# Four-layer graph neural network over 64 graphs of 128 nodes

A Trainium2 kernel in raw Bass, and a series of changes to it. Each change is traced through the code, then its result is given.

The kernel keeps `X`, `ADJT`, `NAT` and `BT` for all 64 graphs in SBUF and runs three loops: layers 0 and 1's projections, layer 1's pairwise part, and layers 2 and 3. The first and last loops take `ROUNDS` = 8 rounds of `SLOTS` = 2 chunks with four graphs each, and chunk slot c owns the four PSUM banks `bank(c, 0)` to `bank(c, 3)`. The pairwise loop handles 1024 groups of eight units: VectorE fills a four-slot ring `HID`, the tensor engine's `product` writes two PSUM banks per group, ScalarE and VectorE split the result into `ZH` and `ZL`, GpSimd makes the weights, and `weighted_sum` reduces them. Each engine runs its own instruction stream, and counting semaphores whose thresholds are computed from the round, slot or group number order the engines against each other.

## The inputs

The reference program's inputs, by name, type and shape:

~~~text
x: float32 [64, 128, 128]
adj: float32 [64, 128, 128]
nodemask: bool [64, 128]
L0_gnn_W: float32 [128, 128]
L0_gnn_b: float32 [128]
L1_gnn_W1: float32 [256, 128]
L1_gnn_b1: float32 [128]
L1_gnn_W2: float32 [128, 128]
L1_gnn_b2: float32 [128]
L1_gnn_gamma: float32 [128]
L1_gnn_beta: float32 [128]
L2_gnn_theta: float32 [128, 128]
L2_gnn_bias: float32 [128]
L3_gnn_W1: float32 [128, 128]
L3_gnn_b1: float32 [128]
L3_gnn_W2: float32 [128, 128]
L3_gnn_b2: float32 [128]
L3_gnn_eps: float32 [1]
~~~

## The kernel

This version passes the check below.

~~~python
from contextlib import ExitStack
import concourse.bass as bass
from concourse import mybir
F32 = mybir.dt.float32
BF16 = mybir.dt.bfloat16
F16 = mybir.dt.float16
U8 = mybir.dt.uint8
ALU = mybir.AluOpType
ACT = mybir.ActivationFunctionType
AX = mybir.AxisListType
P = 128
GRAPHS = 64
EPS = 1e-5
NB = 4
CW = NB * P
SLOTS = 2
ROUNDS = GRAPHS // (NB * SLOTS)
CHUNKS = GRAPHS // NB
UG = 8
GW = UG * P
GROUPS = GRAPHS * P // UG
RING = 4
ITERS = GROUPS // RING
GPG = P // UG
QUAD = 4
QUADS = P // QUAD
PARTS = 3
DVE_UNITS = 1
ACT_UNITS = UG - DVE_UNITS
SZ = 64.0
SW = 64.0
def gnn_stack(nc, x, adj, nodemask, w0, b0, w1, b1, w2, b2, gamma, beta, theta, bias2,
              w31, b31, w32, b32, eps3, out):
    a_scratch = nc.dram_tensor("a_scratch", [GRAPHS, PARTS, P, P], BF16, kind="Internal").ap()
    with ExitStack() as ctx:
        def sb(name, shape, dt=F32):
            return ctx.enter_context(nc.sbuf_tensor(name, shape, dt))
        def sem(name):
            return ctx.enter_context(nc.semaphore(name))
        X = sb("X", [P, GRAPHS * P])
        ADJT = sb("ADJT", [P, GRAPHS * P])
        NAT = sb("NAT", [P, GRAPHS * P])
        BT = sb("BT", [P, GRAPHS * P])
        S = sb("S", [P, GRAPHS])
        DINV = sb("DINV", [P, GRAPHS])
        DSQ = sb("DSQ", [P, GRAPHS])
        MASK = sb("MASK", [P, GRAPHS])
        W0 = sb("W0", [P, P]); W1A = sb("W1A", [P, P]); W1B = sb("W1B", [P, P]); W2 = sb("W2", [P, P])
        W2C = sb("W2C", [P, P])
        NW2C = sb("NW2C", [P, P])
        TH = sb("TH", [P, P]); W31 = sb("W31", [P, P]); W32 = sb("W32", [P, P])
        B0R = sb("B0R", [P, P]); B2R = sb("B2R", [P, P]); BETAR = sb("BETAR", [P, P])
        BIAS2R = sb("BIAS2R", [P, P]); B32R = sb("B32R", [P, P])
        B2C = sb("B2C", [P, P])
        B1 = sb("B1", [P, 1]); NB1 = sb("NB1", [P, 1]); B31 = sb("B31", [P, 1])
        GAM = sb("GAM", [P, 1]); E3 = sb("E3", [P, 1]); E3P1 = sb("E3P1", [P, 1]); EPSC = sb("EPSC", [P, 1])
        MEANS = sb("MEANS", [P, 4])
        IDENT = sb("IDENT", [P, P])
        GAMS = sb("GAMS", [P, 1])
        DIAGE = sb("DIAGE", [P, P])
        NHALF = sb("NHALF", [P, UG])
        MRAW = sb("MRAW", [GRAPHS, P], U8); MROW = sb("MROW", [GRAPHS, P])
        SEL = sb("SEL", [P, QUADS, P], BF16)
        def slots(name, shape, dt=F32):
            return [sb(f"{name}{c}", shape, dt) for c in range(SLOTS)]
        ADJ = slots("ADJ", [P, NB, P])
        H = slots("H", [P, NB, P])
        TT = slots("TT", [P, NB, P])
        T1 = slots("T1", [P, NB, P])
        AF = slots("AF", [P, NB, P])
        APART = slots("APART", [P, NB, PARTS, P], BF16)
        ST = slots("ST", [P, NB, 6]); MV = slots("MV", [P, NB, 2])
        SD = slots("SD", [P, NB]); RS = slots("RS", [P, NB]); NM = slots("NM", [P, NB])
        RSD = slots("RSD", [P, NB]); NMD = slots("NMD", [P, NB])
        HID = sb("HID", [P, RING, UG, P])
        AROWS = sb("AROWS", [P, 2, QUAD * P], BF16)
        ZH = sb("ZH", [P, RING, UG, P], F16)
        ZL = sb("ZL", [P, RING, UG, P], F16)
        JUNK = [t[:].rearrange("p b l -> p (b l)").bitcast(BF16).rearrange("p (u l) -> p u l", l=P) for t in AF]
        STZ = sb("STZ", [P, RING, DVE_UNITS, 6])
        VAR = sb("VAR", [P, RING, UG, 2])
        VE = sb("VE", [P, RING, UG]); RSTD = sb("RSTD", [P, RING, UG]); W32F = sb("W32F", [P, RING, UG])
        W16 = sb("W16", [P, RING, UG, 2], F16)
        PS = ctx.enter_context(nc.psum_tensor("PS", [P, 8, 512], F32))
        def bank(c, k):
            return PS[:, 4 * c + k, :].rearrange("p (b l) -> p b l", b=NB)
        def chunk(t, n):
            return t[:, bass.ds(n * CW, CW)].rearrange("p (b l) -> p b l", b=NB)
        def graph_at(base):
            if isinstance(base, int):
                return base * RING // GPG
            return nc.s_assert_within(base >> 2, 0, GRAPHS - 1,
                                      skip_runtime_bounds_check_because="base is below ITERS")
        def rows4(t):
            return t[:, :].rearrange("p (o l) -> p o l", o=1).broadcast_to([P, NB, P])
        def cols4(t, n):
            return t[:, bass.ds(n * NB, NB)].rearrange("p (b o) -> p b o", o=1).broadcast_to([P, NB, P])
        weights_in = sem("weights_in"); passed = sem("passed")
        const_step = sem("const_step"); pool_const = sem("pool_const"); ident_ready = sem("ident_ready")
        setup_step = sem("setup_step"); setup_done = sem("setup_done")
        mask_turned = sem("mask_turned")
        loaded = [sem(f"loaded{c}") for c in range(SLOTS)]
        reloaded = [sem(f"reloaded{c}") for c in range(SLOTS)]
        a_stored = [sem(f"a_stored{c}") for c in range(SLOTS)]
        out_stored = [sem(f"out_stored{c}") for c in range(SLOTS)]
        class Norm:
            def __init__(self, n):
                self.stats, self.var, self.std, self.rstd, self.scale, self.scaled, self.h = (
                    sem(f"ln{n}_{s}") for s in ("stats", "var", "std", "rstd", "scale", "scaled", "h"))
        ln = [Norm(n) for n in range(4)]
        adj_turned = sem("adj_turned"); adjt_kept = sem("adjt_kept"); rowsum = sem("rowsum")
        l0_agg = sem("l0_agg"); l0_agg_copied = sem("l0_agg_copied"); l0_out = sem("l0_out")
        l0_biased = sem("l0_biased"); x1_ready = sem("x1_ready")
        h_turned = sem("h_turned"); h_turned_copied = sem("h_turned_copied")
        ab_ready = sem("ab_ready"); na_kept = sem("na_kept"); b_kept = sem("b_kept")
        a_prod = sem("a_prod"); a_full = sem("a_full"); a_part0 = sem("a_part0")
        a_rest = sem("a_rest"); a_part1 = sem("a_part1"); a_part2 = sem("a_part2")
        rows_in = sem("rows_in"); hid_ready = sem("hid_ready"); z_ready = sem("z_ready")
        zl_ready = sem("zl_ready")
        act_used = sem("act_used")
        bn_done = sem("bn_done"); var_ready = sem("var_ready")
        weight_step = sem("weight_step"); weight_ready = sem("weight_ready")
        ring_free = sem("ring_free"); u_free = sem("u_free")
        deg_ready = sem("deg_ready"); deg_root = sem("deg_root"); dinv_ready = sem("dinv_ready")
        beta_prod = sem("beta_prod"); beta_added = sem("beta_added"); u_scaled = sem("u_scaled"); u_turned = sem("u_turned")
        x2_ready = sem("x2_ready"); bias_added = sem("bias_added")
        l2_agg = sem("l2_agg"); l2_agg_copied = sem("l2_agg_copied"); l2_out = sem("l2_out")
        l2_normed = sem("l2_normed"); x3_ready = sem("x3_ready")
        l3_agg = sem("l3_agg"); l3_agg_copied = sem("l3_agg_copied"); l3_mid = sem("l3_mid")
        l3_relu = sem("l3_relu"); l3_out = sem("l3_out"); l3_biased = sem("l3_biased")
        l3_masked = sem("l3_masked"); x4_ready = sem("x4_ready")
        WEIGHT_LOADS = 17
        def wait_apart(eng, semaphore, count):
            eng.wait_ge(semaphore, count)
            eng.sem_inc(passed, 1)
        block = ctx.enter_context(nc.Block())
        @block.sync
        def _(sp):
            def column(v):
                return v.rearrange("(p o) -> p o", o=1)
            def everywhere(v):
                return v.rearrange("(o l) -> o l", o=1).broadcast_to([P, P])
            def load(n, c):
                sp.dma_start(chunk(X, n), x[bass.ds(n * NB, NB)].rearrange("b n f -> n b f")).then_inc(loaded[c], 16)
                sp.dma_start(ADJ[c][:], adj[bass.ds(n * NB, NB)].rearrange("b n f -> n b f")).then_inc(loaded[c], 16)
            def store_a(n, c):
                sp.wait_ge(a_part2, n + 1)
                sp.dma_start(a_scratch[bass.ds(n * NB, NB)].rearrange("b t i l -> i (b t) l"),
                             APART[c][:].rearrange("p b t l -> p (b t) l")).then_inc(a_stored[c], 16)
            for c in range(SLOTS):
                load(c, c)
                sp.sem_inc(a_stored[c], 16)
            for dst, src in ((W0, w0), (W1A, w1[0:P]), (W1B, w1[P:2 * P]), (W2, w2), (TH, theta),
                             (W31, w31), (W32, w32), (B0R, everywhere(b0)), (B2R, everywhere(b2)),
                             (BETAR, everywhere(beta)), (BIAS2R, everywhere(bias2)), (B32R, everywhere(b32)),
                             (B1, column(b1)), (B31, column(b31)), (GAM, column(gamma)),
                             (E3, eps3.rearrange("(o l) -> o l", o=1).broadcast_to([P, 1])), (MRAW, nodemask)):
                sp.dma_start(dst[:], src).then_inc(weights_in, 16)
            with sp.Fori(1, ROUNDS) as r:
                for c in range(SLOTS):
                    sp.wait_ge(adj_turned, r * SLOTS + (c + 1 - SLOTS))
                    sp.wait_ge(rowsum, r * SLOTS + (c + 1 - SLOTS))
                    load(r * SLOTS + c, c)
                for c in range(SLOTS):
                    store_a((r - 1) * SLOTS + c, c)
            for c in range(SLOTS):
                store_a((ROUNDS - 1) * SLOTS + c, c)
            for c in range(SLOTS):
                sp.wait_ge(a_stored[c], 16 * (ROUNDS + 1))
            def load_rows(b, slot):
                sp.dma_start(AROWS[0:PARTS * QUADS, slot, :],
                             a_scratch[b].rearrange("t (q s) l -> (t q) (s l)", s=QUAD)).then_inc(rows_in, 16)
            load_rows(0, 0)
            sp.wait_ge(rows_in, 16)
            load_rows(1, 1)
            with sp.Fori(1, GRAPHS // 2) as t:
                for k in range(2):
                    sp.wait_ge(rows_in, t * 32 + 16 * k)
                    sp.wait_ge(z_ready, t * (4 * GPG) + 2 * GPG * (k - 1))
                    load_rows(t * 2 + k, k)
            def reload(n, c):
                sp.dma_start(ADJ[c][:], adj[bass.ds(n * NB, NB)].rearrange("b n f -> n b f")).then_inc(reloaded[c], 16)
            def store_out(n, c):
                sp.wait_ge(x4_ready, n + 1)
                sp.dma_start(out[bass.ds(n * NB, NB)].rearrange("b n f -> n b f"), chunk(X, n)).then_inc(out_stored[c], 16)
            for c in range(SLOTS):
                reload(c, c)
            with sp.Fori(1, ROUNDS) as r:
                for c in range(SLOTS):
                    sp.wait_ge(l3_agg, r * SLOTS + (c + 1 - SLOTS))
                    reload(r * SLOTS + c, c)
                for c in range(SLOTS):
                    store_out((r - 1) * SLOTS + c, c)
            for c in range(SLOTS):
                store_out((ROUNDS - 1) * SLOTS + c, c)
            for c in range(SLOTS):
                sp.wait_ge(out_stored[c], 16 * ROUNDS)
        @block.gpsimd
        def _(pool):
            nc.gpsimd.memset(IDENT[:], 0.0).then_inc(const_step, 1)
            nc.gpsimd.memset(SEL[:], 0.0).then_inc(const_step, 1)
            nc.gpsimd.memset(AROWS[:], 0.0).then_inc(pool_const, 1)
            nc.gpsimd.memset(NHALF[:], -0.5).then_inc(pool_const, 1)
            nc.gpsimd.memset(EPSC[:], EPS).then_inc(pool_const, 1)
            pool.wait_ge(const_step, 2)
            nc.gpsimd.affine_select(out=IDENT[:], in_=IDENT[:], compare_op=ALU.not_equal, fill=1.0, base=0,
                                    pattern=[[-1, P]], channel_multiplier=1).then_inc(ident_ready, 1)
            for t in range(PARTS):
                pool.wait_ge(const_step, 2 + t)
                nc.gpsimd.affine_select(out=SEL[:], in_=SEL[:], compare_op=ALU.not_equal, fill=1.0, base=-QUADS * t,
                                        pattern=[[-1, QUADS], [0, P]], channel_multiplier=1).then_inc(const_step, 1)
            pool.wait_ge(adjt_kept, CHUNKS)
            pool.wait_ge(pool_const, 3)
            with pool.Fori(0, ITERS) as it:
                for s in range(RING):
                    g1 = it * RING + (s + 1)
                    pool.wait_ge(act_used, it * (2 * RING) + 2 * (s + 1))
                    wait_apart(pool, var_ready, g1)
                    nc.gpsimd.tensor_scalar(VE[:, s], VAR[:, s, :, 1], 1.0 / (SZ * SZ * SW * SW), EPS / (SW * SW),
                                            ALU.mult, ALU.add).then_inc(weight_step, 1)
                    pool.wait_ge(weight_step, it * (3 * RING) + (3 * s + 1))
                    nc.gpsimd.tensor_tensor(RSTD[:, s], VE[:, s], NHALF[:], ALU.pow).then_inc(weight_step, 1)
                    pool.wait_ge(weight_step, it * (3 * RING) + (3 * s + 2))
                    turned = ADJT[:, bass.ds(it * (RING * UG) + s * UG, UG)]
                    nc.gpsimd.tensor_tensor(W32F[:, s], RSTD[:, s], turned, ALU.mult)
                    nc.gpsimd.tensor_tensor(W16[:, s, :, 0], RSTD[:, s], turned, ALU.mult).then_inc(weight_step, 1)
                    pool.wait_ge(weight_step, it * (3 * RING) + (3 * s + 3))
                    nc.gpsimd.tensor_tensor(W16[:, s, :, 1], W32F[:, s], W16[:, s, :, 0],
                                            ALU.subtract).then_inc(weight_ready, 1)
            with pool.Fori(0, ROUNDS) as r:
                for c in range(SLOTS):
                    n = r * SLOTS + c
                    if c == 0:
                        pool.wait_ge(rowsum, CHUNKS)
                    nc.gpsimd.tensor_tensor(T1[c][:], rows4(BETAR), cols4(S, n), ALU.mult).then_inc(beta_prod, 1)
                for c in range(SLOTS):
                    n = r * SLOTS + c
                    pool.wait_ge(beta_prod, n + 1)
                    nc.gpsimd.tensor_tensor(chunk(X, n), chunk(X, n), T1[c][:], ALU.add).then_inc(beta_added, 1)
                for c in range(SLOTS):
                    n = r * SLOTS + c
                    wait_apart(pool, ln[2].h, n + 1)
                    nc.gpsimd.tensor_tensor(chunk(X, n), chunk(X, n), rows4(BIAS2R), ALU.add).then_inc(bias_added, 1)
                pool.wait_ge(x4_ready, r * SLOTS + SLOTS)
        @block.scalar
        def _(act):
            def norm_std(L, c, n):
                act.wait_ge(L.var, n + 1)
                nc.scalar.activation(SD[c][:], MV[c][:, :, 1], ACT.Sqrt, bias=EPSC[:, 0:1]).then_inc(L.std, 1)
            def norm_relu(L, c, n, rs, nm, ready):
                wait_apart(act, ready, n + 1)
                for b in range(NB):
                    ins = nc.scalar.activation(H[c][:, b, :], X[:, bass.ds(n * CW + b * P, P)], ACT.Relu,
                                               bias=nm[c][:, b:b + 1], scale=rs[c][:, b:b + 1])
                ins.then_inc(L.h, 1)
            act.wait_ge(pool_const, 3)
            act.wait_ge(setup_done, 1)
            with act.Fori(0, ROUNDS) as r:
                for c in range(SLOTS):
                    n = r * SLOTS + c
                    act.wait_ge(adj_turned, n + 1)
                    nc.scalar.activation(chunk(ADJT, n), bank(c, 0), ACT.Copy).then_inc(adjt_kept, 1)
                for c in range(SLOTS):
                    norm_std(ln[0], c, r * SLOTS + c)
                for c in range(SLOTS):
                    norm_relu(ln[0], c, r * SLOTS + c, RS, NM, ln[0].scale)
                for c in range(SLOTS):
                    n = r * SLOTS + c
                    act.wait_ge(l0_agg, n + 1)
                    nc.scalar.activation(TT[c][:], bank(c, 1), ACT.Copy).then_inc(l0_agg_copied, 1)
                for c in range(SLOTS):
                    norm_std(ln[1], c, r * SLOTS + c)
                for c in range(SLOTS):
                    norm_relu(ln[1], c, r * SLOTS + c, RS, NM, ln[1].scale)
                for c in range(SLOTS):
                    n = r * SLOTS + c
                    act.wait_ge(h_turned, n + 1)
                    nc.scalar.activation(TT[c][:], bank(c, 3), ACT.Copy).then_inc(h_turned_copied, 1)
                for c in range(SLOTS):
                    n = r * SLOTS + c
                    act.wait_ge(ab_ready, n + 1)
                    nc.scalar.activation(H[c][:], bank(c, 0), ACT.Identity, bias=NB1[:, 0:1], scale=-1.0)
                    nc.scalar.activation(chunk(NAT, n), bank(c, 0), ACT.Identity, bias=NB1[:, 0:1],
                                         scale=-1.0).then_inc(na_kept, 1)
                for c in range(SLOTS):
                    n = r * SLOTS + c
                    act.wait_ge(a_full, n + 1)
                    act.wait_ge(a_stored[c], r * 16 + 16)
                    nc.scalar.activation(APART[c][:, :, 0, :], AF[c][:], ACT.Copy).then_inc(a_part0, 1)
                for c in range(SLOTS):
                    n = r * SLOTS + c
                    act.wait_ge(a_rest, n + 1)
                    nc.scalar.activation(APART[c][:, :, 1, :], T1[c][:], ACT.Copy).then_inc(a_part1, 1)
            with act.Fori(0, ITERS) as it:
                for s in range(RING):
                    zb = 2 * (s % 2)
                    act.wait_ge(z_ready, it * (2 * RING) + 2 * (s + 1))
                    act.wait_ge(ring_free, it * RING + (s + 1))
                    nc.scalar.activation(ZH[:, s].rearrange("p u l -> p (u l)"),
                                         PS[:, zb:zb + 2, :].rearrange("p a l -> p (a l)"), ACT.Copy)
                    for u in range(ACT_UNITS):
                        ins = nc.scalar.activation(JUNK[s % 2][:, u, :], PS[:, zb + u // QUAD, (u % QUAD) * P:(u % QUAD + 1) * P],
                                                   ACT.Square, scale=float(P) ** -0.5,
                                                   accum_out=VAR[:, s, u, 1:2])
                        if u in (QUAD - 1, ACT_UNITS - 1):
                            ins.then_inc(act_used, 1)
            act.wait_ge(deg_ready, 1)
            nc.scalar.activation(DSQ[:], DINV[:], ACT.Sqrt).then_inc(deg_root, 1)
            act.wait_ge(u_free, GROUPS // 2 + 2)
            with act.Fori(0, ROUNDS) as r:
                for c in range(SLOTS):
                    n = r * SLOTS + c
                    nc.scalar.activation(AF[c][:], chunk(NAT, n), ACT.Copy, scale=GAMS[:, 0:1]).then_inc(u_scaled, 1)
                for c in range(SLOTS):
                    norm_std(ln[2], c, r * SLOTS + c)
                for c in range(SLOTS):
                    norm_relu(ln[2], c, r * SLOTS + c, RSD, NMD, ln[2].scaled)
                for c in range(SLOTS):
                    n = r * SLOTS + c
                    act.wait_ge(l2_agg, n + 1)
                    nc.scalar.activation(TT[c][:], bank(c, 1), ACT.Copy).then_inc(l2_agg_copied, 1)
                for c in range(SLOTS):
                    norm_std(ln[3], c, r * SLOTS + c)
                for c in range(SLOTS):
                    norm_relu(ln[3], c, r * SLOTS + c, RS, NM, ln[3].scale)
                for c in range(SLOTS):
                    n = r * SLOTS + c
                    act.wait_ge(l3_agg, n + 1)
                    nc.scalar.activation(TT[c][:], bank(c, 3), ACT.Copy).then_inc(l3_agg_copied, 1)
                for c in range(SLOTS):
                    n = r * SLOTS + c
                    act.wait_ge(l3_mid, n + 1)
                    nc.scalar.activation(AF[c][:], bank(c, 0), ACT.Relu, bias=B31[:, 0:1]).then_inc(l3_relu, 1)
                act.wait_ge(l3_out, r * SLOTS + SLOTS)
        @block.vector
        def _(dve):
            def norm_stats(L, c, n):
                for b in range(NB):
                    ins = nc.vector.bn_stats(ST[c][:, b, :], X[:, bass.ds(n * CW + b * P, P)])
                ins.then_inc(L.stats, 1)
            def norm_var(L, c, n):
                wait_apart(dve, L.stats, n + 1)
                for b in range(NB):
                    ins = nc.vector.bn_aggr(MV[c][:, b, :], ST[c][:, b, :])
                ins.then_inc(L.var, 1)
            def norm_rstd(L, c, n):
                dve.wait_ge(L.std, n + 1)
                nc.vector.reciprocal(RS[c][:], SD[c][:]).then_inc(L.rstd, 1)
            def norm_shift(L, c, n):
                dve.wait_ge(L.rstd, n + 1)
                nc.vector.scalar_tensor_tensor(out=NM[c][:], in0=MV[c][:, :, 0], scalar=-1.0, in1=RS[c][:],
                                               op0=ALU.mult, op1=ALU.mult).then_inc(L.scale, 1)
            dve.wait_ge(weights_in, 16 * WEIGHT_LOADS)
            nc.vector.tensor_reduce(MEANS[:, 0:1], W2[:], AX.X, ALU.add)
            nc.vector.tensor_reduce(MEANS[:, 1:2], B2R[:], AX.X, ALU.add)
            nc.vector.tensor_scalar(NB1[:], B1[:], -1.0, None, ALU.mult)
            nc.vector.tensor_copy(MROW[:], MRAW[:])
            nc.vector.tensor_scalar(E3P1[:], E3[:], 1.0, None, ALU.add).then_inc(setup_step, 1)
            dve.wait_ge(setup_step, 1)
            nc.vector.tensor_scalar(MEANS[:, 2:4], MEANS[:, 0:2], 1.0 / P, None, ALU.mult).then_inc(setup_step, 1)
            dve.wait_ge(setup_step, 2)
            dve.wait_ge(ident_ready, 1)
            nc.vector.tensor_scalar(W2C[:], W2[:], MEANS[:, 2:3], SZ, ALU.subtract, ALU.mult)
            nc.vector.tensor_scalar(NW2C[:], W2[:], MEANS[:, 2:3], -SZ, ALU.subtract, ALU.mult)
            nc.vector.tensor_scalar(B2C[:], B2R[:], MEANS[:, 3:4], SZ, ALU.subtract, ALU.mult)
            nc.vector.tensor_scalar(GAMS[:], GAM[:], 1.0 / (SZ * SW), None, ALU.mult)
            nc.vector.tensor_scalar(DIAGE[:], IDENT[:], E3P1[:, 0:1], None, ALU.mult).then_inc(setup_done, 1)
            with dve.Fori(0, ROUNDS) as r:
                for c in range(SLOTS):
                    dve.wait_ge(loaded[c], r * 32 + 32)
                    norm_stats(ln[0], c, r * SLOTS + c)
                for c in range(SLOTS):
                    norm_var(ln[0], c, r * SLOTS + c)
                for c in range(SLOTS):
                    n = r * SLOTS + c
                    nc.vector.tensor_reduce(S[:, bass.ds(n * NB, NB)], ADJ[c][:], AX.X, ALU.add).then_inc(rowsum, 1)
                for c in range(SLOTS):
                    norm_rstd(ln[0], c, r * SLOTS + c)
                for c in range(SLOTS):
                    norm_shift(ln[0], c, r * SLOTS + c)
                for c in range(SLOTS):
                    n = r * SLOTS + c
                    dve.wait_ge(l0_out, n + 1)
                    nc.vector.tensor_tensor(T1[c][:], bank(c, 2), rows4(B0R), ALU.add).then_inc(l0_biased, 1)
                for c in range(SLOTS):
                    n = r * SLOTS + c
                    dve.wait_ge(l0_biased, n + 1)
                    nc.vector.scalar_tensor_tensor(out=chunk(X, n), in0=T1[c][:], scalar=0.0, in1=chunk(X, n),
                                                   op0=ALU.max, op1=ALU.add).then_inc(x1_ready, 1)
                for c in range(SLOTS):
                    wait_apart(dve, x1_ready, r * SLOTS + (c + 1))
                    norm_stats(ln[1], c, r * SLOTS + c)
                for c in range(SLOTS):
                    norm_var(ln[1], c, r * SLOTS + c)
                for c in range(SLOTS):
                    norm_rstd(ln[1], c, r * SLOTS + c)
                for c in range(SLOTS):
                    norm_shift(ln[1], c, r * SLOTS + c)
                for c in range(SLOTS):
                    n = r * SLOTS + c
                    dve.wait_ge(ab_ready, n + 1)
                    nc.vector.tensor_copy(chunk(BT, n), bank(c, 1)).then_inc(b_kept, 1)
                for c in range(SLOTS):
                    n = r * SLOTS + c
                    dve.wait_ge(a_prod, n + 1)
                    nc.vector.tensor_tensor(AF[c][:], bank(c, 2), rows4(B2C), ALU.add).then_inc(a_full, 1)
                for c in range(SLOTS):
                    n = r * SLOTS + c
                    dve.wait_ge(a_part0, n + 1)
                    nc.vector.tensor_tensor(T1[c][:], AF[c][:], APART[c][:, :, 0, :], ALU.subtract).then_inc(a_rest, 1)
                for c in range(SLOTS):
                    n = r * SLOTS + c
                    dve.wait_ge(a_part1, n + 1)
                    nc.vector.tensor_tensor(APART[c][:, :, 2, :], T1[c][:], APART[c][:, :, 1, :],
                                            ALU.subtract).then_inc(a_part2, 1)
            def hidden(cols, graph, slot):
                a = NAT[:, bass.ds(cols, UG)].rearrange("p (u o) -> p u o", o=1).broadcast_to([P, UG, P])
                b = BT[:, bass.ds(graph * P, P)].rearrange("p (o j) -> p o j", o=1).broadcast_to([P, UG, P])
                nc.vector.tensor_tensor(HID[:, slot], a, b, ALU.max).then_inc(hid_ready, 1)
            def keep_u(it, pair):
                dve.wait_ge(ring_free, it * RING + (2 * pair + 2 + RING))
                nc.vector.tensor_reduce(NAT[:, bass.ds(it * (RING * UG) + pair * 2 * UG, 2 * UG)],
                                        PS[:, 6 + pair, 0:4 * UG].rearrange("p (i t) -> p i t", t=2),
                                        AX.X, ALU.add).then_inc(u_free, 1)
            def group(it, s, ahead, keep):
                def low_part(q):
                    dve.wait_ge(act_used, it * (2 * RING) + (2 * s + 1 + q))
                    units = slice(QUAD * q, QUAD * (q + 1))
                    nc.vector.tensor_tensor(ZL[:, s, units].rearrange("p u l -> p (u l)"), PS[:, zb + q, :],
                                            ZH[:, s, units].rearrange("p u l -> p (u l)"),
                                            ALU.subtract).then_inc(zl_ready, 1)
                zb = 2 * (s % 2)
                low_part(0)
                if ahead:
                    hidden(it * (RING * UG) + (s + 2) * UG, graph_at(it + (s + 2) // RING), (s + 2) % RING)
                low_part(1)
                for u in range(DVE_UNITS):
                    col = (ACT_UNITS + u) % QUAD * P
                    ins = nc.vector.bn_stats(STZ[:, s, u, :], PS[:, zb + 1, col:col + P])
                ins.then_inc(bn_done, 1)
                if keep and s % 2 == 0:
                    keep_u(it - 1, s // 2)
                wait_apart(dve, bn_done, it * RING + (s + 1))
                for u in range(DVE_UNITS):
                    ins = nc.vector.bn_aggr(VAR[:, s, ACT_UNITS + u, :], STZ[:, s, u, :])
                ins.then_inc(var_ready, 1)
            dve.sem_inc(u_free, 2)
            dve.wait_ge(na_kept, CHUNKS)
            dve.wait_ge(b_kept, CHUNKS)
            hidden(0, 0, 0)
            hidden(UG, 0, 1)
            for s in range(RING):
                group(0, s, True, False)
            with dve.Fori(1, ITERS - 1) as it:
                for s in range(RING):
                    group(it, s, True, True)
            for s in range(RING):
                group(ITERS - 1, s, s + 2 < RING, True)
            for pair in range(2):
                keep_u(ITERS - 1, pair)
            dve.wait_ge(rowsum, CHUNKS)
            nc.vector.tensor_scalar(DINV[:], S[:], 1.0, None, ALU.add).then_inc(deg_ready, 1)
            dve.wait_ge(deg_root, 1)
            nc.vector.reciprocal(DINV[:], DSQ[:]).then_inc(dinv_ready, 1)
            dve.wait_ge(mask_turned, 1)
            nc.vector.tensor_copy(MASK[:], PS[:, 7, 0:GRAPHS]).then_inc(setup_step, 1)
            with dve.Fori(0, ROUNDS) as r:
                for c in range(SLOTS):
                    n = r * SLOTS + c
                    dve.wait_ge(u_turned, n + 1)
                    dve.wait_ge(beta_added, n + 1)
                    nc.vector.tensor_tensor(chunk(X, n), chunk(X, n), bank(c, 0), ALU.add).then_inc(x2_ready, 1)
                for c in range(SLOTS):
                    wait_apart(dve, x2_ready, r * SLOTS + (c + 1))
                    norm_stats(ln[2], c, r * SLOTS + c)
                for c in range(SLOTS):
                    norm_var(ln[2], c, r * SLOTS + c)
                for c in range(SLOTS):
                    norm_rstd(ln[2], c, r * SLOTS + c)
                for c in range(SLOTS):
                    norm_shift(ln[2], c, r * SLOTS + c)
                for c in range(SLOTS):
                    n = r * SLOTS + c
                    dve.wait_ge(ln[2].scale, n + 1)
                    dve.wait_ge(dinv_ready, 1)
                    nc.vector.tensor_tensor(RSD[c][:], RS[c][:], DINV[:, bass.ds(n * NB, NB)], ALU.mult)
                    nc.vector.tensor_tensor(NMD[c][:], NM[c][:], DINV[:, bass.ds(n * NB, NB)],
                                            ALU.mult).then_inc(ln[2].scaled, 1)
                for c in range(SLOTS):
                    n = r * SLOTS + c
                    dve.wait_ge(l2_out, n + 1)
                    nc.vector.tensor_tensor(T1[c][:], bank(c, 2), cols4(DINV, n), ALU.mult).then_inc(l2_normed, 1)
                for c in range(SLOTS):
                    n = r * SLOTS + c
                    dve.wait_ge(l2_normed, n + 1)
                    dve.wait_ge(bias_added, n + 1)
                    nc.vector.tensor_tensor(chunk(X, n), T1[c][:], chunk(X, n), ALU.add).then_inc(x3_ready, 1)
                for c in range(SLOTS):
                    wait_apart(dve, x3_ready, r * SLOTS + (c + 1))
                    norm_stats(ln[3], c, r * SLOTS + c)
                for c in range(SLOTS):
                    norm_var(ln[3], c, r * SLOTS + c)
                for c in range(SLOTS):
                    norm_rstd(ln[3], c, r * SLOTS + c)
                for c in range(SLOTS):
                    norm_shift(ln[3], c, r * SLOTS + c)
                for c in range(SLOTS):
                    n = r * SLOTS + c
                    dve.wait_ge(l3_out, n + 1)
                    nc.vector.tensor_tensor(T1[c][:], bank(c, 1), rows4(B32R), ALU.add).then_inc(l3_biased, 1)
                for c in range(SLOTS):
                    n = r * SLOTS + c
                    dve.wait_ge(l3_biased, n + 1)
                    dve.wait_ge(setup_step, 3)
                    nc.vector.tensor_tensor(T1[c][:], T1[c][:], cols4(MASK, n), ALU.mult).then_inc(l3_masked, 1)
                for c in range(SLOTS):
                    n = r * SLOTS + c
                    dve.wait_ge(l3_masked, n + 1)
                    nc.vector.tensor_tensor(chunk(X, n), T1[c][:], chunk(X, n), ALU.add).then_inc(x4_ready, 1)
        @block.tensor
        def _(pe):
            def four(dst, c, lhs, rhs, *more):
                pairs = [(lhs, rhs), *more]
                for b in range(NB):
                    for k, (l, m) in enumerate(pairs):
                        ins = nc.tensor.matmul(dst[:, b, :], l(b), m(b), start=(k == 0), stop=(k == len(pairs) - 1))
                return ins
            def graph_of(t, n):
                return lambda b: t[:, bass.ds(n * CW + b * P, P)]
            pe.wait_ge(ident_ready, 1)
            pe.wait_ge(setup_done, 1)
            with pe.Fori(0, ROUNDS) as r:
                for c in range(SLOTS):
                    n = r * SLOTS + c
                    pe.wait_ge(loaded[c], r * 32 + 32)
                    for b in range(NB):
                        ins = nc.tensor.transpose(bank(c, 0)[:, b, :], ADJ[c][:, b, :], IDENT[:])
                    ins.then_inc(adj_turned, 1)
                for c in range(SLOTS):
                    n = r * SLOTS + c
                    pe.wait_ge(adjt_kept, n + 1)
                    pe.wait_ge(ln[0].h, n + 1)
                    four(bank(c, 1), c, lambda b: H[c][:, b, :], graph_of(ADJT, n)).then_inc(l0_agg, 1)
                for c in range(SLOTS):
                    n = r * SLOTS + c
                    pe.wait_ge(l0_agg_copied, n + 1)
                    four(bank(c, 2), c, lambda b: TT[c][:, b, :], lambda b: W0[:]).then_inc(l0_out, 1)
                for c in range(SLOTS):
                    n = r * SLOTS + c
                    pe.wait_ge(ln[1].h, n + 1)
                    for b in range(NB):
                        ins = nc.tensor.transpose(bank(c, 3)[:, b, :], H[c][:, b, :], IDENT[:])
                    ins.then_inc(h_turned, 1)
                for c in range(SLOTS):
                    n = r * SLOTS + c
                    pe.wait_ge(h_turned_copied, n + 1)
                    ht = TT[c][:].rearrange("p b l -> p (b l)")
                    nc.tensor.matmul(PS[:, 4 * c, :], W1A[:], ht, start=True, stop=True)
                    nc.tensor.matmul(PS[:, 4 * c + 1, :], W1B[:], ht, start=True, stop=True).then_inc(ab_ready, 1)
                for c in range(SLOTS):
                    n = r * SLOTS + c
                    pe.wait_ge(na_kept, n + 1)
                    for b in range(NB):
                        ins = nc.tensor.matmul(bank(c, 2)[:, b, :], H[c][:, b, :], NW2C[:], start=True, stop=True)
                    ins.then_inc(a_prod, 1)
                pe.wait_ge(b_kept, r * SLOTS + SLOTS)
                pe.wait_ge(a_full, r * SLOTS + SLOTS)
            def product(base, k, first=False):
                graph = graph_at(base)
                if k == 0:
                    pe.wait_ge(rows_in, graph * 16 + 16)
                pe.wait_ge(hid_ready, base * RING + (k + 1))
                for q in range(2):
                    if not first and q == 0:
                        pe.wait_ge(zl_ready, base * (2 * RING) + (2 * k - 3))
                    if not first and q == 1:
                        pe.wait_ge(bn_done, base * RING + (k - 1))
                    zq = PS[:, 2 * (k % 2) + q, :]
                    nc.tensor.matmul(zq, SEL[:, bass.ds((base & 3) * (2 * RING) + (2 * k + q), 1), :].rearrange("p o j -> p (o j)"),
                                     AROWS[:, bass.ds(graph & 1, 1), :].rearrange("p o l -> p (o l)"),
                                     start=True, stop=False, skip_group_check=True)
                    for u in range(QUAD):
                        ins = nc.tensor.matmul(zq[:, u * P:(u + 1) * P], HID[:, k, QUAD * q + u, :], W2C[:],
                                               start=False, stop=(u == QUAD - 1), skip_group_check=True)
                    ins.then_inc(z_ready, 1)
            def weighted_sum(base, k):
                pe.wait_ge(weight_ready, base * RING + (k + 1))
                pe.wait_ge(zl_ready, base * (2 * RING) + (2 * k + 2))
                if k % 2 == 0:
                    pe.wait_ge(u_free, base * 2 + (k // 2 + 1))
                for u in range(UG):
                    col = 2 * ((k % 2) * UG + u)
                    nc.tensor.matmul(PS[:, 6 + k // 2, col:col + 2], ZH[:, k, u, :], W16[:, k, u, :],
                                     start=True, stop=False, skip_group_check=True)
                    ins = nc.tensor.matmul(PS[:, 6 + k // 2, col:col + 1], ZL[:, k, u, :], W16[:, k, u, 0:1],
                                           start=False, stop=True, skip_group_check=True)
                ins.then_inc(ring_free, 1)
            pe.wait_ge(pool_const, 3)
            pe.wait_ge(const_step, 2 + PARTS)
            pe.sem_inc(ring_free, RING)
            product(0, 0, first=True)
            product(0, 1, first=True)
            product(0, 2)
            with pe.Fori(0, ITERS - 1) as it:
                for s in range(RING):
                    product(it + (s + 3) // RING, (s + 3) % RING)
                    weighted_sum(it, s)
            product(ITERS - 1, RING - 1)
            for s in range(RING):
                weighted_sum(ITERS - 1, s)
            pe.wait_ge(bn_done, GROUPS)
            pe.wait_ge(u_free, GROUPS // 2 + 2)
            nc.tensor.transpose(PS[:, 7, 0:GRAPHS], MROW[:], IDENT[0:GRAPHS, 0:GRAPHS]).then_inc(mask_turned, 1)
            pe.wait_ge(setup_step, 3)
            with pe.Fori(0, ROUNDS) as r:
                for c in range(SLOTS):
                    n = r * SLOTS + c
                    pe.wait_ge(u_scaled, n + 1)
                    for b in range(NB):
                        ins = nc.tensor.transpose(bank(c, 0)[:, b, :], AF[c][:, b, :], IDENT[:])
                    ins.then_inc(u_turned, 1)
                for c in range(SLOTS):
                    n = r * SLOTS + c
                    pe.wait_ge(ln[2].h, n + 1)
                    four(bank(c, 1), c, lambda b: H[c][:, b, :], graph_of(ADJT, n),
                         (lambda b: H[c][:, b, :], lambda b: IDENT[:])).then_inc(l2_agg, 1)
                for c in range(SLOTS):
                    n = r * SLOTS + c
                    pe.wait_ge(l2_agg_copied, n + 1)
                    four(bank(c, 2), c, lambda b: TT[c][:, b, :], lambda b: TH[:]).then_inc(l2_out, 1)
                for c in range(SLOTS):
                    n = r * SLOTS + c
                    pe.wait_ge(ln[3].h, n + 1)
                    pe.wait_ge(reloaded[c], r * 16 + 16)
                    four(bank(c, 3), c, lambda b: H[c][:, b, :], lambda b: ADJ[c][:, b, :],
                         (lambda b: H[c][:, b, :], lambda b: DIAGE[:])).then_inc(l3_agg, 1)
                for c in range(SLOTS):
                    n = r * SLOTS + c
                    pe.wait_ge(l3_agg_copied, n + 1)
                    nc.tensor.matmul(PS[:, 4 * c, :], W31[:], TT[c][:].rearrange("p b l -> p (b l)"),
                                     start=True, stop=True).then_inc(l3_mid, 1)
                for c in range(SLOTS):
                    n = r * SLOTS + c
                    pe.wait_ge(l3_relu, n + 1)
                    four(bank(c, 1), c, lambda b: AF[c][:, b, :], lambda b: W32[:]).then_inc(l3_out, 1)
                pe.wait_ge(l3_biased, r * SLOTS + SLOTS)
_ARGS = ["x", "adj", "nodemask", "L0_gnn_W", "L0_gnn_b", "L1_gnn_W1", "L1_gnn_b1", "L1_gnn_W2", "L1_gnn_b2",
         "L1_gnn_gamma", "L1_gnn_beta", "L2_gnn_theta", "L2_gnn_bias", "L3_gnn_W1", "L3_gnn_b1", "L3_gnn_W2",
         "L3_gnn_b2", "L3_gnn_eps"]
def kernel(**inputs):
    import numpy as _np
    import concourse.bacc as _bacc
    from concourse import mybir as _mybir
    from concourse.bass_utils import run_bass_kernel_spmd as _run
    nc = _bacc.Bacc("TRN2", target_bir_lowering=False, num_devices=1)
    arrays, args = {}, []
    for name in _ARGS:
        a = _np.ascontiguousarray(inputs[name])
        if a.dtype == _np.bool_:
            a = a.view(_np.uint8)
        arrays[f"in_{name}"] = a
        args.append(nc.dram_tensor(f"in_{name}", a.shape, _mybir.dt.from_np(a.dtype), kind="ExternalInput").ap())
    out = nc.dram_tensor("out_x", (GRAPHS, P, P), F32, kind="ExternalOutput").ap()
    gnn_stack(nc, *args, out)
    r = _run(nc, [arrays], core_ids=[0])
    return r.results[0]["out_x"]
~~~

## The check

Each version is built for the chip and then run in the instruction-level simulator with its race detector on. The run must end, and the outputs must be finite and agree with the reference within bounds. A version can fail by a data race (a PSUM bank conflict among them), a semaphore race, a deadlock, NaN or inf, wrong values, a read of memory that it has not written, or a refusal by the build. The simulator fills memory that was never written with NaN and refuses most reads of bytes that still belong to an earlier tile.

## Change 1, to the kernel above

~~~diff
--- before.py
+++ after.py
@@ -227,6 +227,7 @@
                     pool.wait_ge(weight_step, it * (3 * RING) + (3 * s + 3))
                     nc.gpsimd.tensor_tensor(W16[:, s, :, 1], W32F[:, s], W16[:, s, :, 0],
                                             ALU.subtract).then_inc(weight_ready, 1)
+            pool.wait_ge(u_free, GROUPS // 2 + 2)
             with pool.Fori(0, ROUNDS) as r:
                 for c in range(SLOTS):
                     n = r * SLOTS + c
@@ -275,10 +276,11 @@
                 for c in range(SLOTS):
                     n = r * SLOTS + c
                     act.wait_ge(h_turned, n + 1)
-                    nc.scalar.activation(TT[c][:], bank(c, 3), ACT.Copy).then_inc(h_turned_copied, 1)
+                    nc.scalar.activation(TT[c][:], bank(c, 1), ACT.Copy).then_inc(h_turned_copied, 1)
                 for c in range(SLOTS):
                     n = r * SLOTS + c
                     act.wait_ge(ab_ready, n + 1)
+                    act.wait_ge(a_stored[c], r * 16 + 16)
                     nc.scalar.activation(H[c][:], bank(c, 0), ACT.Identity, bias=NB1[:, 0:1], scale=-1.0)
                     nc.scalar.activation(chunk(NAT, n), bank(c, 0), ACT.Identity, bias=NB1[:, 0:1],
                                          scale=-1.0).then_inc(na_kept, 1)
~~~

The change makes GpSimd wait on `u_free` before its last loop, points ScalarE's `h_turned_copied` copy at `bank(c, 1)`, and adds an `a_stored` wait before the `na_kept` activations. Two things are to be checked: whether `a_stored[c]` can reach `r * 16 + 16` without work queued behind the new wait, and whether the bank copied into `TT[c]` holds the transposes counted by `h_turned`.

`sp.sem_inc(a_stored[c], 16)` gives 16 ahead of any store, so round 0's threshold is met at once. In round r the threshold counts `store_a((r - 1) * SLOTS + c, c)`, which waits for `a_part2` of round r - 1. VectorE makes that count from `a_part0` and `a_part1`, which ScalarE issued before entering round r. Nothing behind the new wait is needed, so it passes. GpSimd's wait passes too: `dve.sem_inc(u_free, 2)` and 512 `keep_u` calls make 514, which is `GROUPS // 2 + 2`.

`bank(c, k)` is `PS[:, 4 * c + k, :]`. The transposes counted by `h_turned` go to `bank(c, 3)`, while ScalarE now copies `bank(c, 1)`. That bank's last writer is the `four` counted by `l0_agg`, `H[c]` against `ADJT`. Its bytes are written, and the next write there, `PS[:, 4 * c + 1, :]`, waits on `h_turned_copied`, so the read is ordered.

The contents are wrong: `TT[c]` receives layer 0's aggregate in place of the transposed `H[c]`. `W1A` and `W1B` multiply it, so `NAT`, `BT` and all later layers carry finite, wrong values.

Verdict: it gives wrong values.

Result: the version gave wrong values.

~~~text
output 0 (64, 128, 128): relative error 8.162e-01 (under 2e-2 is asked for); farthest at (29, 0, 11): -54.549949645996094 for 236.56488037109375
~~~

## Change 2, to the kernel above

~~~diff
--- before.py
+++ after.py
@@ -331,7 +331,6 @@
                     n = r * SLOTS + c
                     act.wait_ge(l3_mid, n + 1)
                     nc.scalar.activation(AF[c][:], bank(c, 0), ACT.Relu, bias=B31[:, 0:1]).then_inc(l3_relu, 1)
-                act.wait_ge(l3_out, r * SLOTS + SLOTS)
         @block.vector
         def _(dve):
             def norm_stats(L, c, n):
~~~

The change removes ScalarE's wait on `l3_out` at the end of each round of its last loop. Two things are to be checked: whether the next round's `u_scaled` write of `AF[c]` stays behind the `l3_out` matmuls that read `AF[c]`, and whether ScalarE's `l3_relu` read of `bank(c, 0)` stays ahead of the next round's transposes into that bank.

The `l3_out` matmuls read `AF[c][:, b, :]` on the tensor engine after waiting for `l3_relu`. ScalarE writes `AF[c]` again at the top of the next round, in the `u_scaled` activation, and no wait stands in front of that line. With the closing wait gone, the last count ScalarE takes from the tensor engine in round r is `l3_mid` at 2r + 2, for slot 1. Both `l3_mid` matmuls are issued ahead of the round's first `l3_out` matmul, so that count says nothing about any `l3_out` matmul of round r. After slot 1's `l3_relu` activation, ScalarE can start writing `AF[0]` for round r + 1 while the first `l3_out` matmuls of slot 0 still read it.

`bank(c, 0)` is read by ScalarE's `l3_relu` activation. The tensor engine waits for `l3_relu` at n + 1 for each slot before that slot's `l3_out`, and the next round's `u_turned` transposes follow both waits on its queue. The bank is safe. `AF[0]` is not: its rewrite is unordered with the earlier matmul read, a data race.

Verdict: it fails with a data race.

Result: the version failed with a data race.

~~~text
RaceCondition: Single-core race (core 0)
WRITE(AF0) without proper synchronization with prior op READ(AF0) which is PE instruction #27028, but this WRITE is only synchronized with PE instructions through #27027.
Prior Instruction I-2028 :  PE Matmult wait:S[l3_relu]>=R[PE_tmp_1909] out=[dt.float32@PS_set+512:[[4096, 128], [1, 128]]] in=[dt.float32@W32_set:[[128, 128], [1, 128]], dt.float32@AF0_set:[[512, 128], [1, 128]]] start_tensor_calc=True stop_tensor_calc=True tile_size=(128, 128) tile_position=(0, 0) 
Current Instruction I-676 : ACT Activation out=[dt.float32@AF0_set:[[512, 128], [1, 512]]] in=[dt.float32@NAT_set:R[Activation_tmp_674][[8192, 128], [1, 512]], 0, dt.float32@GAMS_set:[[1, 128], [1, 1]], 0] func=ActivationFunctionType.Copy  update:S[u_scaled]++1
~~~

## Change 3, to the kernel above

~~~diff
--- before.py
+++ after.py
@@ -116,7 +116,7 @@
         a_prod = sem("a_prod"); a_full = sem("a_full"); a_part0 = sem("a_part0")
         a_rest = sem("a_rest"); a_part1 = sem("a_part1"); a_part2 = sem("a_part2")
         rows_in = sem("rows_in"); hid_ready = sem("hid_ready"); z_ready = sem("z_ready")
-        zl_ready = sem("zl_ready")
+        zh_ready = sem("zh_ready"); zl_ready = sem("zl_ready")
         act_used = sem("act_used")
         bn_done = sem("bn_done"); var_ready = sem("var_ready")
         weight_step = sem("weight_step"); weight_ready = sem("weight_ready")
@@ -297,7 +297,7 @@
                     act.wait_ge(z_ready, it * (2 * RING) + 2 * (s + 1))
                     act.wait_ge(ring_free, it * RING + (s + 1))
                     nc.scalar.activation(ZH[:, s].rearrange("p u l -> p (u l)"),
-                                         PS[:, zb:zb + 2, :].rearrange("p a l -> p (a l)"), ACT.Copy)
+                                         PS[:, zb:zb + 2, :].rearrange("p a l -> p (a l)"), ACT.Copy).then_inc(zh_ready, 1)
                     for u in range(ACT_UNITS):
                         ins = nc.scalar.activation(JUNK[s % 2][:, u, :], PS[:, zb + u // QUAD, (u % QUAD) * P:(u % QUAD + 1) * P],
                                                    ACT.Square, scale=float(P) ** -0.5,
@@ -331,7 +331,6 @@
                     n = r * SLOTS + c
                     act.wait_ge(l3_mid, n + 1)
                     nc.scalar.activation(AF[c][:], bank(c, 0), ACT.Relu, bias=B31[:, 0:1]).then_inc(l3_relu, 1)
-                act.wait_ge(l3_out, r * SLOTS + SLOTS)
         @block.vector
         def _(dve):
             def norm_stats(L, c, n):
@@ -423,17 +422,13 @@
                                         PS[:, 6 + pair, 0:4 * UG].rearrange("p (i t) -> p i t", t=2),
                                         AX.X, ALU.add).then_inc(u_free, 1)
             def group(it, s, ahead, keep):
-                def low_part(q):
-                    dve.wait_ge(act_used, it * (2 * RING) + (2 * s + 1 + q))
-                    units = slice(QUAD * q, QUAD * (q + 1))
-                    nc.vector.tensor_tensor(ZL[:, s, units].rearrange("p u l -> p (u l)"), PS[:, zb + q, :],
-                                            ZH[:, s, units].rearrange("p u l -> p (u l)"),
-                                            ALU.subtract).then_inc(zl_ready, 1)
-                zb = 2 * (s % 2)
-                low_part(0)
                 if ahead:
                     hidden(it * (RING * UG) + (s + 2) * UG, graph_at(it + (s + 2) // RING), (s + 2) % RING)
-                low_part(1)
+                zb = 2 * (s % 2)
+                dve.wait_ge(zh_ready, it * RING + (s + 1))
+                nc.vector.tensor_tensor(ZL[:, s].rearrange("p u l -> p (u l)"),
+                                        PS[:, zb:zb + 2, :].rearrange("p a l -> p (a l)"),
+                                        ZH[:, s].rearrange("p u l -> p (u l)"), ALU.subtract).then_inc(zl_ready, 1)
                 for u in range(DVE_UNITS):
                     col = (ACT_UNITS + u) % QUAD * P
                     ins = nc.vector.bn_stats(STZ[:, s, u, :], PS[:, zb + 1, col:col + P])
@@ -571,10 +566,9 @@
                     pe.wait_ge(rows_in, graph * 16 + 16)
                 pe.wait_ge(hid_ready, base * RING + (k + 1))
                 for q in range(2):
-                    if not first and q == 0:
-                        pe.wait_ge(zl_ready, base * (2 * RING) + (2 * k - 3))
-                    if not first and q == 1:
-                        pe.wait_ge(bn_done, base * RING + (k - 1))
+                    if not first:
+                        pe.wait_ge(act_used, base * (2 * RING) + (2 * k - 3 + q))
+                        pe.wait_ge((zl_ready, bn_done)[q], base * RING + (k - 1))
                     zq = PS[:, 2 * (k % 2) + q, :]
                     nc.tensor.matmul(zq, SEL[:, bass.ds((base & 3) * (2 * RING) + (2 * k + q), 1), :].rearrange("p o j -> p (o j)"),
                                      AROWS[:, bass.ds(graph & 1, 1), :].rearrange("p o l -> p (o l)"),
@@ -585,7 +579,7 @@
                     ins.then_inc(z_ready, 1)
             def weighted_sum(base, k):
                 pe.wait_ge(weight_ready, base * RING + (k + 1))
-                pe.wait_ge(zl_ready, base * (2 * RING) + (2 * k + 2))
+                pe.wait_ge(zl_ready, base * RING + (k + 1))
                 if k % 2 == 0:
                     pe.wait_ge(u_free, base * 2 + (k // 2 + 1))
                 for u in range(UG):
@@ -608,6 +602,7 @@
             product(ITERS - 1, RING - 1)
             for s in range(RING):
                 weighted_sum(ITERS - 1, s)
+            pe.wait_ge(act_used, 2 * GROUPS)
             pe.wait_ge(bn_done, GROUPS)
             pe.wait_ge(u_free, GROUPS // 2 + 2)
             nc.tensor.transpose(PS[:, 7, 0:GRAPHS], MROW[:], IDENT[0:GRAPHS, 0:GRAPHS]).then_inc(mask_turned, 1)
~~~

The change computes `ZL` in one subtraction per group behind a new `zh_ready`, re-counts the waits in `product` and `weighted_sum`, and drops ScalarE's closing `l3_out` wait. Two things are to be checked: whether the waits in `product` cover every read of the `PS` half it overwrites, and whether each round's `u_scaled` write of `AF[c]` stays behind the previous round's `l3_out` matmuls.

Group g = `base * RING + k` overwrites the banks of group g - 2. ScalarE finishes half q of that group at `act_used` 2(g - 2) + 1 + q = 2g - 3 + q, the awaited count. VectorE's subtraction and `bn_stats` for it bring `zl_ready` and `bn_done` to g - 1, also awaited. `product` is covered.

The `l3_out` matmuls read `AF[c]`, and ScalarE's next `u_scaled` write follows only `l3_mid`. That write is unordered, a second fault, but it lies in the last `ROUNDS` loop, after all 1024 groups.

Group 0 breaks earlier. `zh_ready` is incremented by the `ACT.Copy`; seven `ACT.Square` activations follow it, four reading bank 0 and three bank 1. VectorE's subtraction waits only for `zh_ready` at 1 and reads `PS[:, zb:zb + 2, :]`, banks 0 and 1, on all partitions. No VectorE line awaits `act_used` any more. The Trainium skill's page "PSUM — Partial Sum Buffer" says two engines on one bank and quadrant collide, read against read included. ScalarE and VectorE read bank 0 with nothing between them, a bank conflict.

Verdict: it fails with a data race.

Result: the version failed with a data race.

~~~text
PsumBankConflict: PSUM bank conflict (core 0): DVE READ(PS) and the earlier Activation READ(PS) both use PSUM bank 0, partitions 0-31, and nothing orders them: the earlier instruction is Activation instruction #277 and engine DVE is only synchronized with Activation instructions through #273. Two engines may not access one 2048-byte PSUM bank within the same 32-partition quadrant at the same time, reads included and whether or not their bytes overlap (here partitions 0-127 on Activation and 0-127 on DVE): the bank is one single-ported RAM per partition and the hardware does not arbitrate. On trn2 the NEFF runs to completion and NRT reports TRAINIUM_NC_ERROR_TYPE_PSUM_COLLISION (NRT_EXEC_COMPLETED_WITH_ERR, code 1004), a colliding read can return corrupted data and a colliding Activation or DVE write is mostly dropped; measured for every pairing of a PE write, an Activation read or write and a DVE read or write in one block, clean across quadrants and across banks. Order the two with a semaphore wait, or put them on different banks. (neuron-cc's scheduler fences such pairs, in a pass concourse does not run; Tile serializes the accesses to each PSUM bank.)
[cut]
~~~

## Change 4, to the kernel above

~~~diff
--- before.py
+++ after.py
@@ -27,6 +27,7 @@
 PARTS = 3
 DVE_UNITS = 1
 ACT_UNITS = UG - DVE_UNITS
+AHEAD = 3
 SZ = 64.0
 SW = 64.0
 def gnn_stack(nc, x, adj, nodemask, w0, b0, w1, b1, w2, b2, gamma, beta, theta, bias2,
@@ -413,10 +414,13 @@
                     dve.wait_ge(a_part1, n + 1)
                     nc.vector.tensor_tensor(APART[c][:, :, 2, :], T1[c][:], APART[c][:, :, 1, :],
                                             ALU.subtract).then_inc(a_part2, 1)
-            def hidden(cols, graph, slot):
-                a = NAT[:, bass.ds(cols, UG)].rearrange("p (u o) -> p u o", o=1).broadcast_to([P, UG, P])
-                b = BT[:, bass.ds(graph * P, P)].rearrange("p (o j) -> p o j", o=1).broadcast_to([P, UG, P])
-                nc.vector.tensor_tensor(HID[:, slot], a, b, ALU.max).then_inc(hid_ready, 1)
+            def hidden(base, k, q):
+                a = NAT[:, bass.ds(base * (RING * UG) + (k * UG + q * QUAD), QUAD)]
+                b = BT[:, bass.ds(graph_at(base) * P, P)]
+                nc.vector.tensor_tensor(HID[:, k, q * QUAD:(q + 1) * QUAD],
+                                        a.rearrange("p (u o) -> p u o", o=1).broadcast_to([P, QUAD, P]),
+                                        b.rearrange("p (o j) -> p o j", o=1).broadcast_to([P, QUAD, P]),
+                                        ALU.max).then_inc(hid_ready, 1)
             def keep_u(it, pair):
                 dve.wait_ge(ring_free, it * RING + (2 * pair + 2 + RING))
                 nc.vector.tensor_reduce(NAT[:, bass.ds(it * (RING * UG) + pair * 2 * UG, 2 * UG)],
@@ -432,7 +436,7 @@
                 zb = 2 * (s % 2)
                 low_part(0)
                 if ahead:
-                    hidden(it * (RING * UG) + (s + 2) * UG, graph_at(it + (s + 2) // RING), (s + 2) % RING)
+                    hidden(it + (s + AHEAD) // RING, (s + AHEAD) % RING, 0)
                 low_part(1)
                 for u in range(DVE_UNITS):
                     col = (ACT_UNITS + u) % QUAD * P
@@ -447,15 +451,16 @@
             dve.sem_inc(u_free, 2)
             dve.wait_ge(na_kept, CHUNKS)
             dve.wait_ge(b_kept, CHUNKS)
-            hidden(0, 0, 0)
-            hidden(UG, 0, 1)
+            for k in range(AHEAD):
+                for q in range(2):
+                    hidden(0, k, q)
             for s in range(RING):
                 group(0, s, True, False)
             with dve.Fori(1, ITERS - 1) as it:
                 for s in range(RING):
                     group(it, s, True, True)
             for s in range(RING):
-                group(ITERS - 1, s, s + 2 < RING, True)
+                group(ITERS - 1, s, s + AHEAD < RING, True)
             for pair in range(2):
                 keep_u(ITERS - 1, pair)
             dve.wait_ge(rowsum, CHUNKS)
@@ -569,8 +574,8 @@
                 graph = graph_at(base)
                 if k == 0:
                     pe.wait_ge(rows_in, graph * 16 + 16)
-                pe.wait_ge(hid_ready, base * RING + (k + 1))
                 for q in range(2):
+                    pe.wait_ge(hid_ready, base * (2 * RING) + (2 * k + q + 1))
                     if not first and q == 0:
                         pe.wait_ge(zl_ready, base * (2 * RING) + (2 * k - 3))
                     if not first and q == 1:
~~~

The change splits `hidden` into half-group writes, runs it `AHEAD` = 3 groups ahead, and makes `product` wait on `hid_ready` per half. Two things are to be checked: whether each write into `HID` slot `(s + AHEAD) % RING` follows the last matmul that reads the slot's old contents, and whether `group` issues every half that the `hid_ready` thresholds in `product` count.

Group g = 4 * it + s writes slot `(s + AHEAD) % RING`, whose old contents belong to group g + 3 - 4 = g - 1. The write follows `low_part(0)`, which waits for `act_used` at 2g + 1. ScalarE gives that count only behind `z_ready` at 2g + 2, when group g's products are finished. The Trainium skill's page "PSUM — Partial Sum Buffer" says matmuls complete in program order, so group g - 1's reads are over. The overwrite is ordered.

The prologue issues both halves of groups 0 to 2, six increments. After that `group` calls `hidden` only with a last argument of 0. `group(0, 0)` writes slot 3, half 0, making 7; `group(0, 1)` writes slot 0, half 0, making 8.

`product(0, 3)` waits for 7 at q = 0 and 8 at q = 1. The eighth increment belongs to slot 0, so the wait opens while `HID[:, 3, 4:8]` has never been written, and the matmuls read it. The total of 6 + 1021 increments is also short of 2048, but that starvation begins at group 5; the unwritten read comes at group 3.

Verdict: it reads memory that it has not written, or goes out of bounds.

Result: the version read memory that it had not written, or went out of bounds.

~~~text
RuntimeError: Attempt to read data for sbuf tensor HID (id: 70) accessed memory that's uninitialized
~~~

## Change 5, to the kernel above

~~~diff
--- before.py
+++ after.py
@@ -571,10 +571,9 @@
                     pe.wait_ge(rows_in, graph * 16 + 16)
                 pe.wait_ge(hid_ready, base * RING + (k + 1))
                 for q in range(2):
-                    if not first and q == 0:
-                        pe.wait_ge(zl_ready, base * (2 * RING) + (2 * k - 3))
-                    if not first and q == 1:
-                        pe.wait_ge(bn_done, base * RING + (k - 1))
+                    if not first:
+                        pe.wait_ge(act_used, base * (2 * RING) + (2 * k - 3 + q))
+                        pe.wait_ge((zl_ready, bn_done)[q], base * RING + (k - 1))
                     zq = PS[:, 2 * (k % 2) + q, :]
                     nc.tensor.matmul(zq, SEL[:, bass.ds((base & 3) * (2 * RING) + (2 * k + q), 1), :].rearrange("p o j -> p (o j)"),
                                      AROWS[:, bass.ds(graph & 1, 1), :].rearrange("p o l -> p (o l)"),
@@ -585,7 +584,7 @@
                     ins.then_inc(z_ready, 1)
             def weighted_sum(base, k):
                 pe.wait_ge(weight_ready, base * RING + (k + 1))
-                pe.wait_ge(zl_ready, base * (2 * RING) + (2 * k + 2))
+                pe.wait_ge(zl_ready, base * RING + (k + 1))
                 if k % 2 == 0:
                     pe.wait_ge(u_free, base * 2 + (k // 2 + 1))
                 for u in range(UG):
@@ -608,6 +607,7 @@
             product(ITERS - 1, RING - 1)
             for s in range(RING):
                 weighted_sum(ITERS - 1, s)
+            pe.wait_ge(act_used, 2 * GROUPS)
             pe.wait_ge(bn_done, GROUPS)
             pe.wait_ge(u_free, GROUPS // 2 + 2)
             nc.tensor.transpose(PS[:, 7, 0:GRAPHS], MROW[:], IDENT[0:GRAPHS, 0:GRAPHS]).then_inc(mask_turned, 1)
@@ -643,7 +643,8 @@
                     n = r * SLOTS + c
                     pe.wait_ge(l3_relu, n + 1)
                     four(bank(c, 1), c, lambda b: AF[c][:, b, :], lambda b: W32[:]).then_inc(l3_out, 1)
-                pe.wait_ge(l3_biased, r * SLOTS + SLOTS)
+                for c in range(SLOTS):
+                    pe.wait_ge(l3_biased, r * SLOTS + c + 1)
 _ARGS = ["x", "adj", "nodemask", "L0_gnn_W", "L0_gnn_b", "L1_gnn_W1", "L1_gnn_b1", "L1_gnn_W2", "L1_gnn_b2",
          "L1_gnn_gamma", "L1_gnn_beta", "L2_gnn_theta", "L2_gnn_bias", "L3_gnn_W1", "L3_gnn_b1", "L3_gnn_W2",
          "L3_gnn_b2", "L3_gnn_eps"]
~~~

The change adds `act_used` waits, re-counts the `zl_ready` thresholds in `product` and `weighted_sum`, and splits the closing `l3_biased` wait per slot. Two things are to be checked: whether the `zl_ready` thresholds match the increments that `low_part` makes for each group, and whether the `l3_biased` waits cover every read of `bank(c, 1)` before the next round writes there.

`low_part` increments `zl_ready` twice per group, so after half 0 of group g - 2 the count is 2g - 3, while `product` for group g awaits only g - 1. The count no longer proves that read, but `hid_ready` at g + 1 does: group g's `hidden` is issued in group g - 2 right after `low_part(0)`, and the Trainium skill's page "PSUM — Partial Sum Buffer" calls VectorE's queue strict FIFO. For half 1, `bn_done` at g - 1 stands behind `low_part(1)`. ScalarE's reads are covered by `act_used` at 2g - 3 + q.

In `weighted_sum`, `weight_ready` at g + 1 needs GpSimd, which waits for `var_ready` at g + 1. That increment sits on `bn_aggr`, after both `low_part` calls and a wait on `bn_done`, so `ZL` is written. `act_used` ends at 2 * 1024, the count awaited at the close.

VectorE reads `bank(c, 1)` once per slot under `l3_biased`. The split waits are 2r + 1 and 2r + 2, and the second equals `r * SLOTS + SLOTS`. Both precede the next round's `l2_agg` write, and ScalarE's copy of that bank is awaited through `l2_agg_copied`, so every read is covered.

Verdict: it passes the check.

Result: the version passed the check.

## Change 6, to the kernel above

~~~diff
--- before.py
+++ after.py
@@ -27,6 +27,7 @@
 PARTS = 3
 DVE_UNITS = 1
 ACT_UNITS = UG - DVE_UNITS
+AHEAD = 3
 SZ = 64.0
 SW = 64.0
 def gnn_stack(nc, x, adj, nodemask, w0, b0, w1, b1, w2, b2, gamma, beta, theta, bias2,
@@ -413,10 +414,13 @@
                     dve.wait_ge(a_part1, n + 1)
                     nc.vector.tensor_tensor(APART[c][:, :, 2, :], T1[c][:], APART[c][:, :, 1, :],
                                             ALU.subtract).then_inc(a_part2, 1)
-            def hidden(cols, graph, slot):
-                a = NAT[:, bass.ds(cols, UG)].rearrange("p (u o) -> p u o", o=1).broadcast_to([P, UG, P])
-                b = BT[:, bass.ds(graph * P, P)].rearrange("p (o j) -> p o j", o=1).broadcast_to([P, UG, P])
-                nc.vector.tensor_tensor(HID[:, slot], a, b, ALU.max).then_inc(hid_ready, 1)
+            def hidden(base, k, q):
+                a = NAT[:, bass.ds(base * (RING * UG) + (k * UG + q * QUAD), QUAD)]
+                b = BT[:, bass.ds(graph_at(base) * P, P)]
+                nc.vector.tensor_tensor(HID[:, k, q * QUAD:(q + 1) * QUAD],
+                                        a.rearrange("p (u o) -> p u o", o=1).broadcast_to([P, QUAD, P]),
+                                        b.rearrange("p (o j) -> p o j", o=1).broadcast_to([P, QUAD, P]),
+                                        ALU.max).then_inc(hid_ready, 1)
             def keep_u(it, pair):
                 dve.wait_ge(ring_free, it * RING + (2 * pair + 2 + RING))
                 nc.vector.tensor_reduce(NAT[:, bass.ds(it * (RING * UG) + pair * 2 * UG, 2 * UG)],
@@ -432,12 +436,14 @@
                 zb = 2 * (s % 2)
                 low_part(0)
                 if ahead:
-                    hidden(it * (RING * UG) + (s + 2) * UG, graph_at(it + (s + 2) // RING), (s + 2) % RING)
+                    hidden(it + (s + AHEAD) // RING, (s + AHEAD) % RING, 0)
                 low_part(1)
                 for u in range(DVE_UNITS):
                     col = (ACT_UNITS + u) % QUAD * P
                     ins = nc.vector.bn_stats(STZ[:, s, u, :], PS[:, zb + 1, col:col + P])
                 ins.then_inc(bn_done, 1)
+                if ahead:
+                    hidden(it + (s + AHEAD) // RING, (s + AHEAD) % RING, 1)
                 if keep and s % 2 == 0:
                     keep_u(it - 1, s // 2)
                 wait_apart(dve, bn_done, it * RING + (s + 1))
@@ -447,15 +453,16 @@
             dve.sem_inc(u_free, 2)
             dve.wait_ge(na_kept, CHUNKS)
             dve.wait_ge(b_kept, CHUNKS)
-            hidden(0, 0, 0)
-            hidden(UG, 0, 1)
+            for k in range(AHEAD):
+                for q in range(2):
+                    hidden(0, k, q)
             for s in range(RING):
                 group(0, s, True, False)
             with dve.Fori(1, ITERS - 1) as it:
                 for s in range(RING):
                     group(it, s, True, True)
             for s in range(RING):
-                group(ITERS - 1, s, s + 2 < RING, True)
+                group(ITERS - 1, s, s + AHEAD < RING, True)
             for pair in range(2):
                 keep_u(ITERS - 1, pair)
             dve.wait_ge(rowsum, CHUNKS)
~~~

The change splits `hidden` into two half-group writes, each incrementing `hid_ready`, and runs it `AHEAD` = 3 groups ahead. Two things are to be checked: whether the `hid_ready` threshold in `product` means that both halves of its `HID` slot are written, and whether each write into slot `(s + AHEAD) % RING` follows the matmuls that read that slot's old contents.

`hidden` now increments `hid_ready` once per half, so group g is fully in `HID` only when the count reaches 2g + 2. `product` still waits once, for `base * RING + (k + 1)` = g + 1, ahead of its loop over q. For `product(0, 0, first=True)` that is 1. The first increment comes from `hidden(0, 0, 0)`, which writes `HID[:, 0, 0:4]`; `hidden(0, 0, 1)` writes `HID[:, 0, 4:8]` and makes the second. With `first=True` the q = 1 pass has no other wait on VectorE, so its matmuls can read `HID[:, 0, 4, :]` while the second half is still being written. The threshold does not mean both halves.

Group g writes slot `(s + AHEAD) % RING`, which last held group g - 1. Half 0 follows `low_part(0)`, which waits for `act_used` at 2g + 1; ScalarE gives that only after `z_ready` at 2g + 2, when group g's matmuls, and so group g - 1's, are complete. Half 1 comes later on the same queue. The overwrites are ordered; the read of slot 0's second half is the data race.

Verdict: it fails with a data race.

Result: the version failed with a data race.

~~~text
RaceCondition: Single-core race (core 0)
READ(HID) without proper synchronization with prior op WRITE(HID) which is DVE instruction #445, but this READ is only synchronized with DVE instructions through #444.
Prior Instruction I-965 : DVE TensorTensor out=[dt.float32@HID_set+512:[[4096, 128], [1, 512]]] in=[dt.float32@NAT_set+4:[[8192, 128], [1, 4], [0, 128]], dt.float32@BT_set:[[8192, 128], [0, 4], [1, 128]]] op=AluOpType.max  update:S[hid_ready]++1
Current Instruction I-1544 :  PE Matmult out=[dt.float32@PS_set+512:[[4096, 128], [1, 128]]] in=[dt.float32@W2C_set:[[128, 128], [1, 128]], dt.float32@HID_set+512:[[4096, 128], [1, 128]]] start_tensor_calc=False stop_tensor_calc=False tile_size=(128, 128) tile_position=(0, 0) 
~~~

## Change 7, to the kernel above

~~~diff
--- before.py
+++ after.py
@@ -569,8 +569,8 @@
                 graph = graph_at(base)
                 if k == 0:
                     pe.wait_ge(rows_in, graph * 16 + 16)
-                pe.wait_ge(hid_ready, base * RING + (k + 1))
                 for q in range(2):
+                    pe.wait_ge(hid_ready, base * (2 * RING) + (2 * k + q + 1))
                     if not first and q == 0:
                         pe.wait_ge(zl_ready, base * (2 * RING) + (2 * k - 3))
                     if not first and q == 1:
~~~

The change moves the `hid_ready` wait in `product` into the loop over `q` and gives it a threshold counted per half group. Two things are to be checked: whether the increments that `hidden` makes reach `base * (2 * RING) + (2 * k + q + 1)` for every half, and whether no `hidden` call that a wait needs depends in turn on the `z_ready` behind that wait.

`hidden` writes all eight units of a slot in one `tensor_tensor` and increments `hid_ready` once per group. Over 1024 groups the count ends at 1024, while the new threshold for group g, half q, is 2g + q + 1 and rises to 2048. The increments do not reach it for every half.

The shortage bites at group 1. `hidden(0, 0, 0)` and `hidden(UG, 0, 1)` make `hid_ready` 2, so `product(0, 0, first=True)` passes at 1 and 2 and `z_ready` becomes 2. ScalarE runs group 0 and `act_used` becomes 2. In `group(0, 0)` VectorE issues group 2's `hidden`, making 3. The tensor engine passes q = 0 of `product(0, 1, first=True)` at 3, `z_ready` becomes 3, and q = 1 needs `hid_ready` 4.

The fourth `hidden` is in `group(0, 1)`, behind `low_part(0)`, which waits for `act_used` at 3. ScalarE's group 1 waits for `z_ready` at 4, and that increment is the q = 1 pass itself. Tensor engine, VectorE and ScalarE wait on each other with counts 3, 2 and 3, a deadlock.

Verdict: it deadlocks.

Result: the version deadlocked.

~~~text
DeadlockException: Deadlock detected!
simulate(): machine quiescent with 27 timeline(s) still parked — deadlock:
  Core 0: ACT waits for PE, PE waits for DVE, DVE waits for ACT.
  The program has branches, so an instruction said to be still to come may never run.
  Core 0: ACT is stuck at I-620 (RegisterAlu, just before kernel.py:299): z_ready (Sem165) is 3 and must be >= 4. PE I-1524 (Matmult, ke
~~~
